# Transformer layer with windowed attention, feed-forward blocks and a delta-rule scan

A Trainium2 kernel in raw Bass, and a series of changes to it. Each change is traced through the code, then its result is given.

The kernel walks over eight token blocks of 128. Each `body(t)` overlaps attention of block n = t + 1 with the scan and gated part of block t, and prepares block t + 2. Attention runs 32 units per block, eight per group, in two passes: `scores_max` feeds the row maxima in `mx`, which are split into bf16 pieces, transposed into `max_bank`, copied to `m_rows` and loaded by DMA into `q_stack`; `scores` then computes the shifted scores for the exponential. Stacks live in a ring of three slots, and the vector engine meets its attention work at numbered steps held in `MAX_AT`, `PIECES_AT`, `OUT_AT` and `FRONT_AT`. Each engine has its own instruction stream, and counted semaphores order them.

## The inputs

The reference program's inputs, by name, type and shape:

~~~text
L0_attn_a_x: float32 [2, 1024, 256]
L0_attn_a_Wq: float32 [256, 256]
L0_attn_a_Wk: float32 [256, 256]
L0_attn_a_Wv: float32 [256, 256]
L0_attn_a_Wo: float32 [256, 256]
L0_attn_b_attn_norm_w: float32 [256]
L0_attn_b_Wq: float32 [256, 256]
L0_attn_b_Wk: float32 [256, 256]
L0_attn_b_Wv: float32 [256, 256]
L0_attn_b_conv_q: float32 [256, 4]
L0_attn_b_conv_k: float32 [256, 4]
L0_attn_b_conv_v: float32 [256, 4]
L0_attn_b_Wbeta: float32 [32, 256]
L0_attn_b_out_norm_w: float32 [256]
L0_attn_b_Wout: float32 [256, 256]
L0_attn_b_mlp_norm_w: float32 [256]
L0_attn_b_Wgate: float32 [704, 256]
L0_attn_b_Wup: float32 [704, 256]
L0_attn_b_Wdown: float32 [256, 704]
L0_ffn_w_up_q: int32 [1024, 256]
L0_ffn_w_up_scale: float32 [1024, 4]
L0_ffn_b_up: float32 [1024]
L0_ffn_w_up_lora_a: float32 [256, 16]
L0_ffn_w_up_lora_b: float32 [16, 1024]
L0_ffn_w_down_q: int32 [256, 1024]
L0_ffn_w_down_scale: float32 [256, 16]
L0_ffn_b_down: float32 [256]
L0_ffn_w_down_lora_a: float32 [1024, 16]
L0_ffn_w_down_lora_b: float32 [16, 256]
~~~

## The kernel

This version passes the check below. Parts that the changes do not touch are left out, as marked.

~~~python
import concourse.bass as bass
from concourse import mybir
from contextlib import ExitStack
F32 = mybir.dt.float32
BF16 = mybir.dt.bfloat16
I32 = mybir.dt.int32
ACT = mybir.ActivationFunctionType
ALU = mybir.AluOpType
AX = mybir.AxisListType
B, T, D = 2, 1024, 256
H, DK = 32, 8
W = 128
NB = T // W
BT = B * W
KT = D // 128
HH = D // 128
HPH = H // HH
FF = 1024
FT = FF // 128
RANK = 16
QBLK = 64
INTER = 704
IT = (INTER + 127) // 128
TAPS = 4
C = 4
NC_ = W // C
VH = 2
VR = DK // VH
PAIRS_K = [(i, j) for j in range(C - 1) for i in range(j + 1, C)]
KV = DK + VR
PAIRS_Q = [(i, j) for i in range(C) for j in range(i + 1)]
NPK, NPQ = len(PAIRS_K), len(PAIRS_Q)
PIECE_PAIRS = [(0, 0), (0, 1), (1, 0), (1, 1), (0, 2), (2, 0)]
SROWS = DK * len(PIECE_PAIRS)
MROW = SROWS
PADROW = SROWS + 3
BIG = 1e30
LOG_EXP_SET = "natural_log_exp_and_others"
LN_EPS, RMS_EPS, L2_MIN2 = 1e-5, 1e-6, 1e-24
HALF = FT // 2
SUB = 32
SPAN = W + SUB
VE = DK + 1
RING = 3
STEP = 3
AHEAD = 3
PASS1 = [(0, s) for s in range(13, 21)] + [(1, s) for s in range(24, 32)]
DONE_EARLY = 3
HOLD_AT = 10
NEXT_AT = {"rstd": 3, "turn": 6, "queries": 8, "keys": 9, "second": 11, "third": 13}
TURN_AT = 22
UPG = HPH // 2
NG = B * HH
def layer_program(nc, a):
    with ExitStack() as ctx:
        def sb(name, shape, dt=F32):
            return ctx.enter_context(nc.sbuf_tensor(name, shape, dt))
        def sem(name):
            return ctx.enter_context(nc.semaphore(name))
        q_pieces = nc.dram_tensor("q_pieces", (NB, 3, HH, 128, B, W), BF16, kind="Internal").ap()
        k_pieces = nc.dram_tensor("k_pieces", (3, HH, 128, B, W + T), BF16, kind="Internal").ap()
        lane_q = nc.dram_tensor("lane_q", (B, HH, 128, W), F32, kind="Internal").ap()
        lane_k = nc.dram_tensor("lane_k", (B, HH, 128, W), F32, kind="Internal").ap()
        lane_v = nc.dram_tensor("lane_v", (B, HH, 128, W), F32, kind="Internal").ap()
        lane_o = nc.dram_tensor("lane_o", (B, HH, 128, W), F32, kind="Internal").ap()
        ident = sb("ident", [128, 128])
        ones = sb("ones", [128, 128])
        head_sum = sb("head_sum", [128, 128])
        to_lanes = sb("to_lanes", [128, B * HH, 128])
# ... lines 70 to 115 left out
        tok_next = sqk[:, 0].rearrange("p (b d) -> p b d", b=B)
        q_stack = sb("q_stack", [128, RING, HPH, W], BF16)
        k_stack = sb("k_stack", [128, RING, HPH, 2 * W], BF16)
        v_ext = sb("v_ext", [128, B, 2, H, VE])
        mx = sb("mx", [128, NG, HPH])
        nmx = sb("nmx", [128, HPH])
        mpieces = sb("mpieces", [128, NG, 3, HPH], BF16)
        m_rows = sb("m_rows", [3 * HPH, 2, W], BF16)
        probs = sb("probs", [128, 2, 2 * 2 * W])
        tri_mask_f = probs[:, 0, 0:2 * W]
        edge_mask_f = probs[:, 0, 2 * W:2 * W + 2 * SUB]
        sq = probs[:, 1, 0:D]
        o_rows = tok_c[:].rearrange("p b d -> p (b d)")
        rden = sb("rden", [128, HPH])
        raw = sb("raw", [128, 3, HH, B, TAPS - 1 + W])
        prodk = hid[:].rearrange("p a b -> p (a b)").rearrange("p (h b q c) -> p h b q c", h=HH, b=B, q=NPK + NPQ)
# ... lines 132 to 149 left out
        bank = [ctx.enter_context(nc.psum_tensor(f"bank{i}", [128, 512], F32)) for i in range(8)]
# ... lines 151 to 172 left out
        tok_next_ready = sem("tok_next_ready")
        turned_next = sem("turned_next")
        feat_next = sem("feat_next")
        vars_ready = sem("vars_ready")
        rstd_ready = sem("rstd_ready")
        tok_ready = sem("tok_ready")
        turned = sem("turned")
        feat_ready = sem("feat_ready")
        qkv_done = sem("qkv_done")
        piece1 = sem("piece1")
        rest1 = sem("rest1")
        rest2 = sem("rest2")
        nident_ready = sem("nident_ready")
        piece2 = sem("piece2")
        piece3 = sem("piece3")
        v_done = sem("v_done")
        pieces_out = sem("pieces_out")
        stacks_in = [sem(f"stacks_in{r}") for r in range(RING)]
        pad_in = [sem(f"pad_in{r}") for r in range(RING)]
        stack_init = sem("stack_init")
        sq_rstd = sem("sq_rstd")
        scores1 = sem("scores1")
        max_done = sem("max_done")
        mpieces_ready = sem("mpieces_ready")
        m_turned = sem("m_turned")
        m_copied = sem("m_copied")
        m_in = [sem(f"m_in{r}") for r in range(RING)]
        scores2 = sem("scores2")
        exp_done = sem("exp_done")
        pv_done = sem("pv_done")
        o_copied = sem("o_copied")
        o_turned = sem("o_turned")
        o_scaled = sem("o_scaled")
        wo_done = sem("wo_done")
        x1_ready = sem("x1_ready")
        x1b_ready = sem("x1b_ready")
        hid_done = sem("hid_done")
# ... lines 210 to 261 left out
        N_UNITS = B * H // 2
        STACK_DMAS = 2 * len(PIECE_PAIRS) + 1
        x_v = a["x"].rearrange("b (n p) d -> n p b d", p=W)
        out_v = a["out"].rearrange("b (n p) d -> n p b d", p=W)
        plain = [
            (wo_a[:], a["wo_a"].rearrange("(k p) n -> p k n", p=128)),
            (b_up[:], a["b_up"]),
            (b_dn[:], a["b_dn"].broadcast_to([128, D])),
            (conv_w[:], a["conv_w"]),
            (wqkv_b[:], a["wqkv_b"].rearrange("(k p) n -> p k n", p=128)),
# ... lines 272 to 291 left out
        def terms_of(engine, cs, steps=range(C)):
            qc = q_l[:].rearrange("p k (c i) -> p i c k", i=C)
            n_c = cs.stop - cs.start
            for i in steps:
                for v in range(VR):
                    engine.tensor_tensor(out_terms[:, v, :, i, 0:DK], state[:, cs, v, :, C], qc[:, i, cs, :], ALU.mult)
                last = engine.tensor_tensor(
                    out_terms[:, :, :, i, DK:DK + C],
                    mm_[:, i, :, cs].rearrange("p j (o c) -> p o c j", o=1).broadcast_to([128, VR, n_c, C]),
                    u_l[:, cs].rearrange("p c v j -> p v c j"), ALU.mult)
            return last
        def slot(n, g):
            return (n * NG + g) % RING
        def turns(n, g):
            return (n * NG + g) // RING + 1
        @block.sync
        def _(sp):
            def load_x(n):
                if n >= 2:
                    sp.wait_ge(tm_ready, n - 1)
                sp.dma_start(x_next, x_v[n:n + 1].rearrange("n p b d -> (n p) b d")).then_inc(x_loaded, 16)
            def load_residual(n):
                sp.wait_ge(x_used, n + 1)
                sp.dma_start(x_in[:], x_v[n:n + 1].rearrange("n p b d -> (n p) b d")).then_inc(x_again, 16)
            def load_stacks(n, g):
                b, hh = divmod(g, HH)
                r = slot(n, g)
                sp.dma_start(q_stack[MROW:MROW + 3, r], a["zero_rows"]).then_inc(stacks_in[r], 16)
                for at, (i, j) in enumerate(PIECE_PAIRS):
                    rows = slice(at * DK, (at + 1) * DK)
                    sp.dma_start(q_stack[rows, r], q_pieces[n:n + 1, i, hh, :, b, :].rearrange(
                        "n (h d) t -> d (n h) t", d=DK)).then_inc(stacks_in[r], 16)
                    sp.dma_start(k_stack[rows, r], k_pieces[j, hh, :, b, n * W:n * W + 2 * W].rearrange(
                        "(h d) t -> d h t", d=DK)).then_inc(stacks_in[r], 16)
            def load_pad(n, r):
                sp.dma_start(k_stack[PADROW:PADROW + 1, r],
                             a["pad_row"][:, n * W:(n + 2) * W].rearrange("a (o t) -> a o t", o=1)
                             .broadcast_to([1, HPH, 2 * W])).then_inc(pad_in[r], 16)
            def next_stacks(n, g):
                sp.wait_ge(scores2, (n * NG + g - RING + 1) * UPG)
                load_stacks(n, g)
                if n == 1 and g < RING:
                    load_pad(1, slot(n, g))
            def pieces_to_dram(n):
                sp.wait_ge(piece3, n * 2 + 2)
                for p in range(3):
                    sp.dma_start(q_pieces[n:n + 1, p].rearrange("n h p b t -> p (n h) b t"),
                                 pieces[:, 0, p, :].rearrange("p (h b t) -> p h b t", h=HH, b=B)
                                 ).then_inc(pieces_out, 16)
                    for hh in range(HH):
                        sp.dma_start(k_pieces[p, hh, :, :, n * W + W:n * W + 2 * W],
                                     pieces[:, 1, p, hh * BT:(hh + 1) * BT].rearrange("p (b t) -> p b t", b=B)
                                     ).then_inc(pieces_out, 16)
            def load_max(n, g):
                sp.wait_ge(m_copied, n * NG + g + 1)
                for j in range(3):
                    sp.dma_start(q_stack[MROW + j:MROW + j + 1, slot(n, g)], m_rows[j * HPH:(j + 1) * HPH, g % 2, :]
                                 ).then_inc(m_in[slot(n, g)], 16)
            def outputs_out(n):
                sp.wait_ge(o_ready, n + 1)
                sp.dma_start(lane_o.rearrange("b hh (h v) t -> (b hh h) (v t)", v=VR),
                             o_l.rearrange("p v c i -> p (v c i)")).then_inc(o_out, 16)
            def outputs_in(n):
                sp.wait_ge(o_out, n * 16 + 16)
                for hh in range(HH):
                    sp.dma_start(o_t[:, hh], lane_o[:, hh].rearrange("b p t -> p b t")).then_inc(o_in, 16)
            def to_lanes_dma(n, after_c):
# ... lines 359 to 368 left out
                for src, dst in ((lane_q, q_l), (lane_k, k_l)):
                    sp.dma_start(dst[:].rearrange("p k t -> p (k t)"),
                                 src.rearrange("b hh (h o d) t -> (b hh h) o (d t)", o=1, d=DK)
                                 .broadcast_to([B * H, VH, DK * W])).then_inc(lanes_in, 16)
                sp.dma_start(v_l[:].rearrange("p k t -> p (k t)"),
                             lane_v.rearrange("b hh (h v) t -> (b hh h) (v t)", v=VR)).then_inc(lanes_in, 16)
            def body(t, scan=True, following=True, front=True):
                n = t + 1
                if following:
                    next_stacks(n, 3)
                if front:
                    pieces_to_dram(t + 2)
                    sp.wait_ge(pieces_out, (t + 2) * 144 + 144)
                    next_stacks(t + 2, 0)
                if following:
                    load_max(n, 3)
                if front:
                    next_stacks(t + 2, 1)
                    next_stacks(t + 2, 2)
                    load_max(t + 2, 0)
                    load_max(t + 2, 1)
                if scan:
                    outputs_out(t)
                    outputs_in(t)
                if front:
                    load_max(t + 2, 2)
                    load_residual(t + 2)
                if following:
                    to_lanes_dma(n, scan)
                if t + 3 < NB:
                    load_x(t + 3)
                if scan:
                    sp.wait_ge(out_ready, t + 1)
                    sp.dma_start(out_v[t:t + 1].rearrange("n p b d -> (n p) b d"), z_c[:]
                                 ).then_inc(out_stored, 16)
# ... lines 404 to 421 left out
            sp.wait_ge(stack_init, 2)
            for g in range(RING):
                load_stacks(0, g)
                load_pad(0, g)
# ... lines 426 to 436 left out
        def _(pool):
# ... lines 438 to 452 left out
            def first_terms(n):
                pool.wait_ge(scanned, n + 1)
                terms_of(pool, slice(0, NC_ // 2)).then_inc(terms_ready, 1)
# ... lines 456 to 461 left out
            def residual(n):
                pool.wait_ge(y_ready, n + 1)
                pool.tensor_tensor(x2_c[:], x2_c[:], z_c[:], ALU.add).then_inc(xy_ready, 1)
# ... lines 465 to 476 left out
            def values_til(n):
                pool.wait_ge(tm_ready, n + 1)
                pool.tensor_copy(first[:, :, :, :, DK], til[:, :, :, DK:KV].rearrange("p c i v -> p c v i")
                                 ).then_inc(til_ready, 1)
            def body(t, scan=True, following=True):
                nonlocal steps
                steps = 0
                if scan:
                    first_terms(t)
                if following:
                    ffn_bias(t + 1)
                if scan:
                    residual(t)
                    ffn_bias_c(t)
                if following:
                    pair_rows(t + 1)
                    values_til(t + 1)
                pool.sem_clear(gstep)
# ... lines 495 to 500 left out
        def _(act):
# ... lines 502 to 507 left out
            for half in range(128 // QBLK):
                rows = slice(half * QBLK, (half + 1) * QBLK)
                for scales, name, tiles in ((s_up, "s_up", KT), (s_dn, "s_dn", FT)):
                    src = a[name].rearrange("(k h) n -> h k n", h=128 // QBLK)[half:half + 1]
                    act.dma_start(scales[rows].rearrange("p (k n) -> p k n", k=tiles),
                                  src.broadcast_to([QBLK, tiles, src.shape[2]])).then_inc(quant_in, 16)
            for dst, src in [(lora_a_up, a["lora_a_up"]), (lora_b_dn, a["lora_b_dn"]),
                             (lora_b_up, a["lora_b_up"]), (lora_a_dn, a["lora_a_dn"])]:
# ... lines 516 to 522 left out
            def rsqrt(dst, src, tmp, e, scale):
                done(act.activation(tmp, src, ACT.Ln, bias=eps[:, e:e + 1], scale=scale))
                return act.activation(dst, tmp, ACT.Exp, scale=-0.5)
            def norm_next(n):
                act.wait_ge(vars_next, n + 1)
                rsqrt(rstd[:], mv[:, :, 1], lnv[:], 0, 1.0).then_inc(rstd_next, 1)
            def turn_next(n):
                act.wait_ge(turned_next, n + 1)
                act.copy(feat_c[:].rearrange("p k b t -> p (k b t)"), bank[7][:]).then_inc(feat_next, 1)
            def norm_a(n, k):
                act.wait_ge(vars_ready, n * 2 + k)
                rsqrt(rstd[:], mv[:, :, 1], lnv[:], 0, 1.0).then_inc(rstd_ready, 1)
            def turn_a(n, k):
                act.wait_ge(turned, n * 3 + k)
                act.copy(feat[:].rearrange("p k b t -> p (k b t)"), bank[0][:]).then_inc(feat_ready, 1)
            def turn_c(n, k):
                act.wait_ge(turned_c, n * 2 + k)
                act.copy(feat_c[:].rearrange("p k b t -> p (k b t)"), bank[7][:]).then_inc(feat_c_ready, 1)
# ... lines 541 to 545 left out
            def piece_first(n, s, after_p):
                act.wait_ge(qkv_done, n * 3 + s + 1)
                if after_p and s == 0:
                    act.wait_ge(lanes_out, (n - 1) * 96)
                    act.wait_ge(prod_ready, (n - 1) * HH)
                act.copy(pieces[:, s, 0], bank[6 + s][:]).then_inc(piece1, 1)
            def piece_second(n, s):
                act.wait_ge(rest1, n * 2 + s + 1)
                act.copy(pieces[:, s, 1], bank[6 + s][:]).then_inc(piece2, 1)
            def piece_third(n, s):
                act.wait_ge(rest2, n * 2 + s + 1)
                act.copy(pieces[:, s, 2], bank[6 + s][:]).then_inc(piece3, 1)
            def values_out(n):
                act.wait_ge(qkv_done, n * 3 + 3)
                for b in range(B):
                    last = act.copy(v_ext[:, b, 1, :, 0:DK],
                                    bank[6][:, b * D:(b + 1) * D].rearrange("p (h d) -> p h d", d=DK))
                last.then_inc(v_done, 1)
            def max_rows(n, g):
                act.wait_ge(m_turned, n * NG + g + 1)
                if n * NG + g >= 2:
                    act.wait_ge(m_in[slot(n, g - 2)], turns(n, g - 2) * 48)
                act.copy(m_rows[:, g % 2], max_bank[0:3 * HPH, 0:W]).then_inc(m_copied, 1)
            def exp_of(n, u):
                act.wait_ge(scores2, n * N_UNITS + u + 1)
                act.activation(probs[:, u % 2], score_bank[u % 2][:], ACT.Exp,
                               scale=float(DK) ** -0.5).then_inc(exp_done, 1)
            def out_rows(n, g):
                act.wait_ge(pv_done, n * NG + g + 1)
                if g:
                    act.wait_ge(o_turned, n * NG + g)
                act.copy(o_rows, bank[5][:]).then_inc(o_copied, 1)
            def attention(n, after_c, front):
                for u in range(N_UNITS):
                    exp_of(n, u)
                    if u == HOLD_AT and after_c:
                        hold(n - 1)
                    if front:
                        if u == NEXT_AT["rstd"]:
                            norm_next(n + 1)
                        if u == NEXT_AT["turn"]:
                            turn_next(n + 1)
                        if u == NEXT_AT["queries"]:
                            piece_first(n + 1, 0, after_c)
                        if u == NEXT_AT["keys"]:
                            piece_first(n + 1, 1, after_c)
                        for s in range(2):
                            if u == NEXT_AT["second"] + s:
                                piece_second(n + 1, s)
                            if u == NEXT_AT["third"] + s:
                                piece_third(n + 1, s)
                    if u == TURN_AT:
                        max_rows(n, 3)
                    if u and u % UPG == 0:
                        out_rows(n, u // UPG - 1)
                out_rows(n, NG - 1)
                done(act.copy(v_ext[:, :, 0, :, 0:DK], v_ext[:, :, 1, :, 0:DK]))
                turn_a(n, 1)
                if front:
                    max_rows(n + 1, 0)
                    values_out(n + 1)
                    max_rows(n + 1, 1)
            def ffn_start(n):
                norm_a(n, 1)
                turn_a(n, 2)
            def ffn(n, lo, hi):
                for i in range(lo, hi):
                    act.wait_ge(hid_done, n * FT + i + 1)
                    act.activation(hid[:, i, :], bank[1 + i % 2][:, 0:BT], ACT.Relu,
                                   bias=b_up[:, i:i + 1]).then_inc(hid_ready, 1)
# ... lines 616 to 625 left out
            def beta_exp_of(n):
                act.wait_ge(projb_done, n * 4 + 1)
                act.activation(beta_l[:], bank[4][:, 0:W], ACT.Exp, scale=-1.0).then_inc(beta_exp, 1)
# ... lines 629 to 647 left out
            def pairs_out(n):
                act.wait_ge(pairs_done, n + 1)
                act.copy(pair_l.rearrange("p a c -> p (a c)"), bank[3][:]).then_inc(pairs_copied, 1)
            def output_squares(n):
                act.wait_ge(o_in, n * 32 + 32)
                act.activation(o_n, o_t, ACT.Square).then_inc(osq_ready, 1)
            def output_rstd(n):
                act.wait_ge(oss_done, n + 1)
                rsqrt(rs_o[:], bank[6][:, 0:BT], rs_o[:], 1, 1.0 / D).then_inc(ors_ready, 1)
# ... lines 657 to 671 left out
            def norm_c(n):
                act.wait_ge(var_c_ready, n + 1)
                rsqrt(rstd_c[:], mv_c[:, :, 1], lnv_c[:], 0, 1.0).then_inc(rstd_c_ready, 1)
            def ffn_c(n, lo, hi):
                for i in range(lo, hi):
# ... lines 677 to 679 left out
                    act.activation(hid_c[:, i % HALF, :], bank[6 + i % 2][:, 0:BT], ACT.Relu,
                                   bias=b_up[:, i:i + 1]).then_inc(hid_c_ready, 1)
            def body(t, scan=True, following=True, front=True):
                nonlocal steps
                steps = 0
                n = t + 1
                if scan and not following:
                    hold(t)
                if following:
                    attention(n, scan, front)
                    ffn_start(n)
                    ffn(n, 0, FT)
                if following:
                    norms_z(n)
                    turn_a(n, 3)
                    beta_exp_of(n)
                    raw_of(n, 0)
                    raw_of(n, 1)
                if front:
                    max_rows(t + 2, 2)
                if following:
                    raw_of(n, 2)
                if scan:
                    output_squares(t)
                    output_rstd(t)
                    y_norm(t)
                if scan:
                    turn_c(t, 1)
                if following:
                    silu_twice(n, 0)
                if scan:
                    gate_of(t, 0)
                if following:
                    silu_twice(n, 1)
                if scan:
                    gate_of(t, 1)
                if following:
                    silu_twice(n, 2)
                if scan:
                    for i in range(2, IT):
                        gate_of(t, i)
                nc.scalar.preload_act_table_set(LOG_EXP_SET)
                if following:
                    l2_norms(n)
                if scan:
                    norm_c(t)
                if following:
                    pairs_out(n)
                if scan:
                    turn_c(t, 2)
                    ffn_c(t, 0, FT)
                act.sem_clear(astep)
# ... lines 732 to 734 left out
            for s in range(2):
                piece_first(0, s, False)
            for s in range(2):
                piece_second(0, s)
            for s in range(2):
                piece_third(0, s)
            act.wait_ge(zeroed, 6)
            values_out(0)
            act.wait_ge(weights_in, 16 * (len(plain) + IT))
            for g in range(DONE_EARLY):
                max_rows(0, g)
            act.sem_clear(astep)
            body(-1, scan=False)
            for t in range(NB - 2):
                body(t)
            body(NB - 2, front=False)
            body(NB - 1, following=False, front=False)
        MAX_AT = {4 * AHEAD + STEP * s + STEP - 1: (dn, (DONE_EARLY * UPG + at) % N_UNITS) for at, (dn, s) in enumerate(PASS1)}
        PIECES_AT = {4 * AHEAD + STEP * 21 + k: (0, 3, k) for k in range(4)}
        OUT_AT = {4 * AHEAD + STEP * s + 1: g for g, s in enumerate((11, 19, 27))}
        FRONT_AT = {4 * AHEAD + STEP * s: what for s, what in ((1, "vars"), (3, "apply"))}
        CUTS = (4 * AHEAD + STEP * N_UNITS) // 4, 28, 29, NC_
        @block.vector
        def _(dve):
            steps = 0
            def mark(ins):
                nonlocal steps
                steps += 1
                ins.then_inc(vstep, 1)
                return steps
            def done(ins):
                dve.wait_ge(vstep, mark(ins))
            def flat(x):
                return x[:].rearrange("p b d -> p (b d)")
            def variance(src, st, m_v, ready):
                for b in range(B):
                    last = dve.bn_stats(st[:, b], src[:, b])
# ... lines 772 to 781 left out
            def normalise(src, dst, st, m_v, rs, ready, rs_sem, rs_count):
                variance(src, st, m_v, ready)
                return subtract_scale(src, dst, m_v, rs, rs_sem, rs_count)
            def norm_next_vars(n):
                dve.wait_ge(x_loaded, n * 16 + 16)
                variance(x_next, stats, mv, vars_next)
            def norm_next_apply(n):
                subtract_scale(x_next, tok_next, mv, rstd, rstd_next, n + 1).then_inc(tok_next_ready, 1)
# ... lines 790 to 808 left out
            def max_pieces(n, g):
                before = None
                for step in range(4):
                    before = max_piece(n, g, step, before)
            def out_scale(n, g):
                b, hh = divmod(g, HH)
                dve.wait_ge(o_turned, n * NG + g + 1)
                ov = bank[0][:].rearrange("p (h e) -> p h e", e=32)
                done(dve.reciprocal(rden[:], ov[:, :, DK]))
                dve.tensor_tensor(
                    tok[:, b, hh * 128:(hh + 1) * 128].rearrange("p (h d) -> p h d", d=DK), ov[:, :, 0:DK],
                    rden[:].rearrange("p (h o) -> p h o", o=1).broadcast_to([128, HPH, DK]),
                    ALU.mult).then_inc(o_scaled, 1)
            def first_residual(n):
# ... lines 823 to 827 left out
            def first_apply(n):
                subtract_scale(x1, tok, mv, rstd, rstd_ready, n * 2 + 1).then_inc(tok_ready, 1)
# ... lines 830 to 837 left out
            def z_of(n):
                subtract_scale(x2, z, mv, rstd, rstd_ready, n * 2 + 2).then_inc(z_ready, 1)
            def convolve(n, s, front):
                dve.wait_ge(raw_ready, n * 3 + s + 1)
                if front and s == 0:
                    dve.wait_ge(pieces_out, n * 144 + 288)
                for tap in range(TAPS):
# ... lines 845 to 856 left out
            def keep_taps():
                dve.tensor_copy(raw[:, :, :, :, 0:TAPS - 1].rearrange("p s h b t -> p (s h b) t"),
                                raw[:, :, :, :, W:W + TAPS - 1].rearrange("p s h b t -> p (s h b) t"))
# ... lines 860 to 867 left out
            def products(n, hh):
# ... lines 869 to 873 left out
                for j in range(C - 1):
                    m = C - 1 - j
                    last = dve.tensor_tensor(prodk[:, hh, :, at:at + m, :], kk[:, :, j + 1:C],
                                             kk[:, :, j:j + 1].broadcast_to([128, B, m, NC_]), ALU.mult)
                    at += m
                for i in range(C):
                    m = i + 1
                    last = dve.tensor_tensor(prodk[:, hh, :, at:at + m, :], kk[:, :, 0:m],
                                             qq[:, :, i:i + 1].broadcast_to([128, B, m, NC_]), ALU.mult)
                    at += m
                last.then_inc(prod_ready, 1)
            def til_first(n):
                dve.wait_ge(lanes_in, n * 48 + 48)
                dve.wait_ge(beta_ready, n + 1)
                for src, width, lo in ((k_l, DK, 0), (v_l, VR, DK)):
                    last = dve.scalar_tensor_tensor(
                        out=til[:, :, :, lo:lo + width].rearrange("p c i k -> p k (c i)"), in0=src[:], scalar=-1.0,
                        in1=beta_l[:].rearrange("p (o t) -> p o t", o=1).broadcast_to([128, width, W]),
                        op0=ALU.mult, op1=ALU.mult)
                mark(last)
# ... lines 894 to 904 left out
            def til_column(n, j):
                m = C - 1 - j
                at = PAIRS_K.index((j + 1, j))
                g = pair_l[:, at:at + m, :].rearrange("p i (c o) -> p c i o", o=1).broadcast_to([128, NC_, m, KV])
                done(dve.tensor_tensor(tmp_til[:, :, 0:m], g, til[:, :, j:j + 1].broadcast_to([128, NC_, m, KV]), ALU.mult))
                last = dve.tensor_tensor(til[:, :, j + 1:C], til[:, :, j + 1:C], tmp_til[:, :, 0:m], ALU.add)
                if j == C - 2:
# ... lines 912 to 965 left out
            def reduce_terms(half):
                cs = slice(half * NC_ // 2, (half + 1) * NC_ // 2)
                return dve.tensor_reduce(o_l[:, :, cs], out_terms, AX.X, ALU.add)
# ... lines 969 to 973 left out
            def second_outputs(terms):
                dve.wait_ge(vstep, terms)
                reduce_terms(1).then_inc(o_ready, 1)
# ... lines 977 to 984 left out
            def y_of(n):
                dve.wait_ge(wout_done, n + 1)
                dve.wait_ge(held, n + 1)
                dve.tensor_tensor(flat(z_c), bank[6][:], flat(z_c), ALU.add).then_inc(y_ready, 1)
# ... lines 989 to 1002 left out
            def third_apply(n):
                subtract_scale(z_c, tok_c, mv_c, rstd_c, rstd_c_ready, n * 2 + 2).then_inc(tok_c_ready, 1)
            def result(n):
# ... lines 1006 to 1009 left out
                last.then_inc(out_ready, 1)
            def body(t, has_scan=True, following=True, front=True):
                nonlocal steps
                steps = 0
# ... lines 1014 to 1087 left out
                if following:
                    til_first(n)
                    pair_scale(n)
                    for j in range(C - 1):
                        til_column(n, j)
                    scan(n, 0, AHEAD, False, False)
                if has_scan:
                    result(t)
# ... lines 1096 to 1142 left out
        def _(pe):
            f = feat[:].rearrange("p k b t -> p k (b t)")
            fc = feat_c[:].rearrange("p k b t -> p k (b t)")
            def turn(src, dst_bank):
                for k in range(KT):
# ... lines 1148 to 1155 left out
            def turn_next(n):
                pe.wait_ge(tok_next_ready, n + 1)
                turn(tok_next, bank[7]).then_inc(turned_next, 1)
            def turn_c(n, k):
                pe.wait_ge(tok_c_ready, n * 2 + k)
                turn(tok_c, bank[7]).then_inc(turned_c, 1)
            def to_tokens(dst, src, w, tiles):
                for b in range(B):
                    for k, m in tiles:
                        last = pe.matmul(dst[:, b * D:(b + 1) * D], src[0:m, k, b * W:(b + 1) * W],
                                         w[0:m, k, :], start=(k == 0), stop=(k == tiles[-1][0]))
                return last
            def to_tokens_c(w, tiles, final):
                for b in range(B):
                    for k, m in tiles:
                        last = pe.matmul(bank[5][:, b * D:(b + 1) * D], hid_c[0:m, k % HALF, b * W:(b + 1) * W],
                                         w[0:m, k, :], start=(b == 0 and k == 0), stop=(k == final),
                                         skip_group_check=True)
                return last
            def queries_keys(n, s):
                if s == 0:
                    pe.wait_ge(feat_next, n + 1)
                for hh in range(HH):
                    for k in range(KT):
                        last = pe.matmul(bank[6 + s][:, hh * BT:(hh + 1) * BT],
                                         wqkv_a[:, k, s * D + hh * 128:s * D + (hh + 1) * 128],
                                         fc[:, k], start=(hh == 0 and k == 0), stop=(k == KT - 1),
                                         skip_group_check=True)
                last.then_inc(qkv_done, 1)
            def leave_out(n, s, j, piece, rest):
                pe.wait_ge(piece, n * 2 + s + 1)
                pe.matmul(bank[6 + s][:], nidentb[:], pieces[:, s, j], start=False, stop=True,
                          skip_group_check=True).then_inc(rest, 1)
            def values_in(n, b):
                for k in range(KT):
                    last = pe.matmul(bank[6][:, b * D:(b + 1) * D], feat_c[:, k, b, :],
                                     wqkv_a[:, k, 2 * D:3 * D], start=(k == 0), stop=(k == KT - 1))
                if b == B - 1:
                    last.then_inc(qkv_done, 1)
            def scores_max(n, u):
                g, v = divmod(u, UPG)
                r = slot(n, g)
                if v == 0:
                    pe.wait_ge(stacks_in[r], turns(n, g) * 16 * STACK_DMAS)
                    if n == 0 and g < RING:
                        pe.wait_ge(pad_in[r], 16)
                    elif n == 1 and g < RING:
                        pe.wait_ge(pad_in[r], 32)
                    if g == DONE_EARLY and n:
                        pe.wait_ge(rn_ready, n * 2)
                if n or u >= 2:
                    pe.wait_ge(max_done, n * N_UNITS + u - 1)
                pb = bank[1 + u % 2][:, 0:2 * SPAN]
                edges = pb.rearrange("p (h k) -> p h k", h=2)
                for e in range(2):
                    pe.matmul(edges[:, :, e * W:e * W + SUB], identb[:],
                              edge_mask[:, e * SUB:(e + 1) * SUB].rearrange("p (o s) -> p o s", o=1)
                              .broadcast_to([128, 2, SUB]), start=(e == 0), stop=False, skip_group_check=True)
                for hp in range(2):
                    for s in range(W // SUB):
                        last = pe.matmul(pb[s * SUB:(s + 1) * SUB, hp * SPAN:(hp + 1) * SPAN],
                                         q_stack[:, r, 2 * v + hp, s * SUB:(s + 1) * SUB],
                                         k_stack[:, r, 2 * v + hp, s * SUB:s * SUB + SPAN],
                                         start=False, stop=True, skip_group_check=True)
                last.then_inc(scores1, 1)
            def turn_max(n, g):
                pe.wait_ge(mpieces_ready, n * NG + g + 1)
                if n or g:
                    pe.wait_ge(m_copied, n * NG + g)
                if g == DONE_EARLY and n + 1 < NB:
                    pe.wait_ge(piece3, n * 2 + 4)
                pe.transpose(max_bank[0:3 * HPH, 0:W], mpieces[:, g].rearrange("p j h -> p (j h)"),
                             identb[:]).then_inc(m_turned, 1)
            def scores(n, u):
                g, v = divmod(u, UPG)
                r = slot(n, g)
                if u == 0 and n:
                    pe.wait_ge(pairs_copied, n)
                if v == 0:
                    pe.wait_ge(m_in[r], turns(n, g) * 48)
                if u >= 2 or n:
                    pe.wait_ge(exp_done, n * N_UNITS + u - 1)
                pb = score_bank[u % 2]
                pe.matmul(pb[:], identb[:], tri_mask[:].rearrange("p (o t) -> p o t", o=1)
                          .broadcast_to([128, 2, 2 * W]), start=True, stop=False, skip_group_check=True)
                for hp in range(2):
                    for kb in range(2):
                        at = (hp * 2 + kb) * W
                        last = pe.matmul(pb[:, at:at + W], k_stack[:, r, 2 * v + hp, kb * W:(kb + 1) * W],
                                         q_stack[:, r, 2 * v + hp, :], start=False, stop=True,
                                         skip_group_check=True)
                last.then_inc(scores2, 1)
            def values(n, u):
                g, v = divmod(u, UPG)
                pe.wait_ge(exp_done, n * N_UNITS + u + 1)
                if v == 0 and g:
                    pe.wait_ge(o_copied, n * NG + g)
                for hp in range(2):
                    b, h = divmod(2 * u + hp, H)
                    row, col = 32 * (h % 4), (h % HPH) // 4 * W
                    for kb in range(2):
                        last = pe.matmul(bank[5][row:row + VE, col:col + W], v_ext[:, b, kb, h, :],
# ... lines 1258 to 1261 left out
            def turn_out(n, g):
                pe.wait_ge(o_copied, n * NG + g + 1)
                if g:
                    pe.wait_ge(o_scaled, n * NG + g)
                for j in range(4):
                    last = pe.transpose(bank[0][:, j * W:(j + 1) * W], o_rows[:, j * W:(j + 1) * W], ident[:])
                last.then_inc(o_turned, 1)
            def attention(n, after_c, front):
                first = {s: (dn, (DONE_EARLY * UPG + at) % N_UNITS) for at, (dn, s) in enumerate(PASS1)}
                pe.wait_ge(v_done, n + 1)
                for u in range(N_UNITS + 1):
                    dn, v = first.get(u, (2, 0))
                    if dn == 0 or dn == 1 and front:
                        scores_max(n + dn, v)
                    if u < N_UNITS:
                        scores(n, u)
                    if front:
# ... lines 1279 to 1284 left out
                        for s in range(2):
                            if u == NEXT_AT["second"] - 1 + s:
                                leave_out(n + 1, s, 0, piece1, rest1)
                            if u == NEXT_AT["third"] - 1 + s:
                                leave_out(n + 1, s, 1, piece2, rest2)
                    if u == TURN_AT:
                        turn_max(n, 3)
                    if u == 1 and n > 1:
                        pe.wait_ge(out_ready, n - 1)
                    if u:
                        values(n, u - 1)
                    if u > UPG and u % UPG == 2:
                        turn_out(n, u // UPG - 1)
                if front:
                    for v in range(UPG, UPG + 4):
                        scores_max(n + 1, v)
                turn_out(n, NG - 1)
                if front:
                    for v in range(UPG + 4, UPG + 6):
# ... lines 1304 to 1329 left out
            def ffn_down(n):
                pe.wait_ge(hid_ready, n * FT + FT)
                to_tokens(bank[3], hid, w_dn, [(k, 128) for k in range(FT)]).then_inc(ffn_done, 1)
# ... lines 1333 to 1340 left out
            def delta_in(n, front):
                for s in range(3):
                    if s == 2 and front:
                        turn_max(n + 1, 2)
                    for hh in range(HH):
# ... lines 1346 to 1350 left out
            def square_sums(n):
                for s in range(2):
                    pe.wait_ge(raw_ready, n * 3 + s + 1)
                    pe.wait_ge(sq_ready, n * 2 + s + 1)
                    pe.matmul(bank[1 + s][:], head_sum[:], sqk[:, s], start=True, stop=True).then_inc(ss_done, 1)
            def pairs(n):
                pe.wait_ge(raw_ready, n * 3 + 3)
                for hh in range(HH):
                    pe.wait_ge(prod_ready, n * HH + hh + 1)
                    for b in range(B):
                        g = b * HH + hh
                        last = pe.matmul(bank[3][:], to_lanes[:, g], prodk[:, hh, b].rearrange("p a c -> p (a c)"),
                                         start=(hh == 0 and b == 0), stop=(hh == HH - 1 and b == B - 1))
                last.then_inc(pairs_done, 1)
            def output_sums(n, front):
                pe.wait_ge(osq_ready, n + 1)
                if front:
                    pe.wait_ge(v_done, n + 3)
                    pe.wait_ge(m_copied, (n + 2) * NG + DONE_EARLY)
                for hh in range(HH):
                    last = pe.matmul(bank[6][:, 0:BT], ones[:], o_n[:, hh].rearrange("p b t -> p (b t)"),
# ... lines 1372 to 1410 left out
            def ffn_c_down(n, half):
                pe.wait_ge(hid_c_ready, n * FT + (half + 1) * HALF)
                to_tokens_c(w_dn, [(k, 128) for k in range(half * HALF, (half + 1) * HALF)], FT - 1
                            ).then_inc((ffn_c_half, ffn_c_done)[half], 1)
            def body(t, scan=True, following=True, front=True):
                n = t + 1
                if following:
                    attention(n, scan, front)
                    ffn_up(n, 0, HALF, front)
                    ffn_up(n, HALF, FT, front)
                    ffn_down(n)
                if front:
                    for v in range(2 * UPG, DONE_EARLY * UPG):
                        scores_max(t + 2, v)
                if following:
                    turn_a(n, 3)
                    beta_in(n, front)
                    delta_in(n, front)
                if scan:
                    output_sums(t, front)
                    output_product(t)
                if scan:
                    turn_c(t, 1)
                    for i in range(IT):
                        gate_up(t, i)
                if following:
                    square_sums(n)
                if scan:
                    mlp_down(t, 0, following)
                    mlp_down(t, 1, following)
                if following:
                    pairs(n)
                if scan:
                    turn_c(t, 2)
                    ffn_c_up(t, 0, HALF + 2)
                    ffn_c_down(t, 0)
                    ffn_c_up(t, HALF + 2, FT)
                    ffn_c_down(t, 1)
# ... lines 1449 to 1483 left out
def kernel(**inputs):
# ... lines 1485 to 1528 left out
    ar["eps"] = np.tile(np.array([[LN_EPS, RMS_EPS, -L2_MIN2, L2_MIN2, 1, -1]], np.float32), (128, 1))
# ... lines 1530 to 1535 left out
    for name, v in ar.items():
        v = np.ascontiguousarray(v)
        arrays[f"in_{name}"] = v
        aps[name] = nc.dram_tensor(f"in_{name}", v.shape, mybir.dt.from_np(v.dtype), kind="ExternalInput").ap()
    aps["out"] = nc.dram_tensor("out_x", (B, T, D), F32, kind="ExternalOutput").ap()
# ... lines 1541 to 1544 left out
~~~

## The check

Each version is built for the chip and then run in the instruction-level simulator with its race detector on. The run must end, and the outputs must be finite and agree with the reference within bounds. A version can fail by a data race (a PSUM bank conflict among them), a semaphore race, a deadlock, NaN or inf, wrong values, a read of memory that it has not written, or a refusal by the build. The simulator fills memory that was never written with NaN and refuses most reads of bytes that still belong to an earlier tile.

## Change 1, to the kernel above

~~~diff
--- before.py
+++ after.py
@@ -750,7 +750,7 @@
             body(NB - 2, front=False)
             body(NB - 1, following=False, front=False)
         MAX_AT = {4 * AHEAD + STEP * s + STEP - 1: (dn, (DONE_EARLY * UPG + at) % N_UNITS) for at, (dn, s) in enumerate(PASS1)}
-        PIECES_AT = {4 * AHEAD + STEP * 21 + k: (0, 3, k) for k in range(4)}
+        PIECES_AT = {4 * AHEAD + STEP * 23 + k: (0, 3, k) for k in range(4)}
         OUT_AT = {4 * AHEAD + STEP * s + 1: g for g, s in enumerate((11, 19, 27))}
         FRONT_AT = {4 * AHEAD + STEP * s: what for s, what in ((1, "vars"), (3, "apply"))}
         CUTS = (4 * AHEAD + STEP * N_UNITS) // 4, 28, 29, NC_
~~~

The change moves the four `PIECES_AT` steps, at which the vector engine runs `max_piece` for group 3, from the 21st to the 23rd multiple of `STEP` past `4 * AHEAD`. Two things are to be checked: whether the vector engine reaches those steps without waiting on tensor work queued behind `turn_max(n, 3)`, and whether the new keys follow every group 3 maximum in `MAX_AT` and share no step with another entry.

`turn_max(n, 3)` stands at unit 22 of the tensor loop and waits for `mpieces_ready` at 4n + 4. The new keys are 12 + 69 + k, steps 81 to 84. In front of them, the steps that use tensor results are the group 3 maxima at 12 + 3s + 2 for s = 13 to 20, fed by `scores_max` at units 13 to 20, and `OUT_AT` steps 46 and 70, fed by `turn_out` at units 10 and 18. All these units come before 22. The first steps fed from behind `turn_max` are 86, from `scores_max(n + 1, 0)` at unit 24, and 94, from `turn_out(n, 2)` at unit 26. Both lie past 84, so no circle forms.

`MAX_AT` holds 53 to 74 in threes for group 3 and 86 to 107 for the next block. `OUT_AT` holds 46, 70 and 94, and `FRONT_AT` holds 15 and 21. Steps 81 to 84 are in none of them, they follow the last group 3 maximum at 74, and 84 is below the key 107 already in use.

Verdict: it passes the check.

Result: the version passed the check.

## Change 2, to the kernel above

~~~diff
--- before.py
+++ after.py
@@ -44,7 +44,7 @@
 RING = 3
 STEP = 3
 AHEAD = 3
-PASS1 = [(0, s) for s in range(13, 21)] + [(1, s) for s in range(24, 32)]
+PASS1 = [(0, s) for s in range(15, 23)] + [(1, s) for s in range(24, 32)]
 DONE_EARLY = 3
 HOLD_AT = 10
 NEXT_AT = {"rstd": 3, "turn": 6, "queries": 8, "keys": 9, "second": 11, "third": 13}
~~~

The change shifts the first eight entries of `PASS1`, which place the group 3 calls of `scores_max` and their maxima, from units 13 to 20 to units 15 to 22. Two things are to be checked: whether every group 3 maximum is in `mx` before the `PIECES_AT` steps read it, and whether `turn_max(n, 3)` can complete before `scores` of unit 24 waits on `m_in`.

The eight group 3 maxima move to steps 12 + 3s + 2 for s = 15 to 22, which are 59 to 80; `PIECES_AT` stays at 75 to 78. Before step 75 of block 0, 24 maxima of groups 0 to 2 and six of group 3 exist, so `max_done` stands at 30. Units 30 and 31 have steps 77 and 80. In the passing kernel step 74 writes the last maximum and step 75 reads `mx`; the vector page of the Trainium skill says that the drain after a vector instruction does not make such a same-engine read safe and that AWS's compiler treats it as needing a semaphore, so the pieces stand behind a wait for the group's maxima, 32 here. Increments 31 and 32 are queued behind that wait on the same in-order vector queue.

The tensor engine does issue `scores_max(0, 31)` at unit 22, since it needs only `max_done` 30. It then stops in `turn_max(0, 3)` on `mpieces_ready` 4. `max_rows(0, 3)` waits for `m_turned` 4 and `load_max(0, 3)` for `m_copied` 4. `scores(0, 24)` is never reached, and nothing else can release the vector engine.

Verdict: it deadlocks.

Result: the version deadlocked.

~~~text
DeadlockException: Deadlock detected!
simulate(): machine quiescent with 17 timeline(s) still parked — deadlock:
  core 0 I-1374: parked on SemWait { wait: SyncWait { sync_type: semaphore, id: 148, ant_name: Some("m_turned"), wait_mode: sem_ge_imm, wait_value: Some(4), wait_reg: None }, receive_overhead_ns: 4 }
  core 0 I-195: parked on SemWait { wait: SyncWait { sync_type: semaphore, id: 149, ant_name: Some("m_copied"), wait_mode: sem_ge_imm, wait_value: Some(4), wait_reg: None }, receive_overhead_ns: 0 }
  core 0 I-3487: parked on SemWait { wait: SyncWait { sync_type: semaphore, id: 146, ant_name: Some("max_done"), wait_mode: sem_ge_imm, wait_value: Some(32), wait_reg: None }, receive_overhead_ns: 7 }
[cut]
~~~

## Change 3, on top of change 1

~~~diff
--- before.py
+++ after.py
@@ -44,11 +44,11 @@
 RING = 3
 STEP = 3
 AHEAD = 3
-PASS1 = [(0, s) for s in range(13, 21)] + [(1, s) for s in range(24, 32)]
+PASS1 = [(0, s) for s in range(15, 23)] + [(1, s) for s in range(24, 32)]
 DONE_EARLY = 3
 HOLD_AT = 10
 NEXT_AT = {"rstd": 3, "turn": 6, "queries": 8, "keys": 9, "second": 11, "third": 13}
-TURN_AT = 22
+TURN_AT = 23
 UPG = HPH // 2
 NG = B * HH
 def layer_program(nc, a):
@@ -188,7 +188,7 @@
         v_done = sem("v_done")
         pieces_out = sem("pieces_out")
         stacks_in = [sem(f"stacks_in{r}") for r in range(RING)]
-        pad_in = [sem(f"pad_in{r}") for r in range(RING)]
+        pad_in = sem("pad_in")
         stack_init = sem("stack_init")
         sq_rstd = sem("sq_rstd")
         scores1 = sem("scores1")
@@ -326,7 +326,7 @@
             def load_pad(n, r):
                 sp.dma_start(k_stack[PADROW:PADROW + 1, r],
                              a["pad_row"][:, n * W:(n + 2) * W].rearrange("a (o t) -> a o t", o=1)
-                             .broadcast_to([1, HPH, 2 * W])).then_inc(pad_in[r], 16)
+                             .broadcast_to([1, HPH, 2 * W])).then_inc(pad_in, 16)
             def next_stacks(n, g):
                 sp.wait_ge(scores2, (n * NG + g - RING + 1) * UPG)
                 load_stacks(n, g)
@@ -594,7 +594,7 @@
                                 piece_second(n + 1, s)
                             if u == NEXT_AT["third"] + s:
                                 piece_third(n + 1, s)
-                    if u == TURN_AT:
+                    if u == TURN_AT + 1:
                         max_rows(n, 3)
                     if u and u % UPG == 0:
                         out_rows(n, u // UPG - 1)
@@ -1179,8 +1179,7 @@
                     for k in range(KT):
                         last = pe.matmul(bank[6 + s][:, hh * BT:(hh + 1) * BT],
                                          wqkv_a[:, k, s * D + hh * 128:s * D + (hh + 1) * 128],
-                                         fc[:, k], start=(hh == 0 and k == 0), stop=(k == KT - 1),
-                                         skip_group_check=True)
+                                         fc[:, k], start=(k == 0), stop=(k == KT - 1))
                 last.then_inc(qkv_done, 1)
             def leave_out(n, s, j, piece, rest):
                 pe.wait_ge(piece, n * 2 + s + 1)
@@ -1197,10 +1196,10 @@
                 r = slot(n, g)
                 if v == 0:
                     pe.wait_ge(stacks_in[r], turns(n, g) * 16 * STACK_DMAS)
-                    if n == 0 and g < RING:
-                        pe.wait_ge(pad_in[r], 16)
+                    if n == 0:
+                        pe.wait_ge(pad_in, 16 * RING)
                     elif n == 1 and g < RING:
-                        pe.wait_ge(pad_in[r], 32)
+                        pe.wait_ge(pad_in, 16 * (RING + g + 1))
                     if g == DONE_EARLY and n:
                         pe.wait_ge(rn_ready, n * 2)
                 if n or u >= 2:
~~~

The change shifts `PASS1`, `TURN_AT` and the scalar `max_rows(n, 3)`, merges `pad_in` into one semaphore, and sets `start` at `k == 0` for each `hh` in `queries_keys`. Two things are to be checked: whether `max_rows(n, 3)` precedes any scalar wait that depends on its own copy, and whether `leave_out` accumulates onto both `hh` halves of `bank[6 + s]`.

With `TURN_AT` at 23, `max_rows(n, 3)` stands at `u == TURN_AT + 1`, unit 24, and every unit begins with `exp_of(n, u)`. In block 0, `exp_of(0, 24)` waits for `scores2` at 25, which `scores(0, 24)` gives. That unit has v = 0 in group 3; `slot(0, 3)` is 0 and `turns(0, 3)` is 2, so it waits for `m_in[0]` at 96. Group 0 gave 48. The other 48 come from `load_max(0, 3)`, which waits for `m_copied` at 4, and the fourth increment is the copy in `max_rows(0, 3)`. The Trainium skill's PSUM page calls the scalar queue strict FIFO, so that copy stays behind `exp_of(0, 24)`. The circle is closed.

In `queries_keys`, the two `hh` halves share one 2 KiB bank. The `start` for `hh` = 1 clears the written bits of columns 0 to 255 too, so `leave_out` overwrites that half instead of adding. This second fault raises no error and would show only in the final comparison, which the stopped run never reaches.

Verdict: it deadlocks.

Result: the version deadlocked.

~~~text
DeadlockException: Deadlock detected!
simulate(): machine quiescent with 18 timeline(s) still parked — deadlock:
  core 0 I-1376: parked on SemWait { wait: SyncWait { sync_type: semaphore, id: 151, ant_name: Some("scores2"), wait_mode: sem_ge_imm, wait_value: Some(25), wait_reg: None }, receive_overhead_ns: 8 }
  core 0 I-1378: parked on DeviceAcquire { device: Engine { engine: Activation, component: WAIT_STAGE }, role: OTHER, parts: DeviceParts { mask: 65535, mode: 0 } }
  core 0 I-195: parked on SemWait { wait: SyncWait { sync_type: semaphore, id: 147, ant_name: Some("m_copied"), wait_mode: sem_ge_imm, wait_value: Some(4), wait_reg: None }, receive_overhead_ns: 0 }
[cut]
~~~

## Change 4, to the kernel above

~~~diff
--- before.py
+++ after.py
@@ -594,7 +594,7 @@
                                 piece_second(n + 1, s)
                             if u == NEXT_AT["third"] + s:
                                 piece_third(n + 1, s)
-                    if u == TURN_AT:
+                    if u == TURN_AT + 1:
                         max_rows(n, 3)
                     if u and u % UPG == 0:
                         out_rows(n, u // UPG - 1)
~~~

The change makes the scalar engine call `max_rows(n, 3)` at unit `TURN_AT + 1`, while the tensor engine keeps `turn_max(n, 3)` at `TURN_AT`. Two things are to be checked: whether no tensor write reuses `max_bank` between the transpose and the later copy, and whether `max_rows(n, 3)` precedes any scalar wait on scores that need the `m_in` load it feeds.

After `turn_max(n, 3)` at unit 22, the tensor engine can run until `scores(n, 24)`, which waits for the 48 counts on `m_in[r]` from `load_max(n, 3)`, itself behind `m_copied`. Four tensor steps of the printed code fall in between: `values(n, 21)`, `scores(n, 23)`, `values(n, 22)` and, with `front`, `scores_max(n + 1, 0)`. They write `bank[5]`, `score_bank[1]` and `bank[1]`. In the unedited kernel they are equally unordered with the copy: the most `exp_done` any of them needs is 32n + 23, given by `exp_of(n, 22)` ahead of `max_rows`. That kernel passes with the race detector on, so none of them touches `max_bank`. The edit admits no fifth write.

At unit 23 the scalar engine first runs `exp_of(n, 23)`, which needs `scores2` at 32n + 24. Unit 23 has v = 7 in group 2, and `scores` waits on `m_in` only at v = 0, so no group 3 load is needed. `exp_of(n, 24)`, the first that needs one, comes after `max_rows(n, 3)`. The copy is reached and releases the load.

Verdict: it passes the check.

Result: the version passed the check.

## Change 5, to the kernel above

~~~diff
--- before.py
+++ after.py
@@ -48,7 +48,7 @@
 DONE_EARLY = 3
 HOLD_AT = 10
 NEXT_AT = {"rstd": 3, "turn": 6, "queries": 8, "keys": 9, "second": 11, "third": 13}
-TURN_AT = 22
+TURN_AT = 23
 UPG = HPH // 2
 NG = B * HH
 def layer_program(nc, a):
~~~

The change raises `TURN_AT` from 22 to 23, so `turn_max(n, 3)` on the tensor engine and `max_rows(n, 3)` on the scalar engine both run one unit later. Two things are to be checked: whether the transpose, copy and `load_max` for group 3 can all complete before `scores` of unit 24 needs `m_in`, and whether `max_bank` is free of other use from the transpose until the copy.

At unit 23 the tensor engine issues `scores(n, 23)` and then `turn_max(n, 3)`. Its pieces come at vector steps 75 to 78, after maxima fed by units 13 to 20. The scalar engine runs `exp_of(n, 23)`, which needs `scores2` at 32n + 24, already issued ahead of the transpose, and then `max_rows(n, 3)`. Its guard on `m_in[slot(n, 1)]` is the count that `scores(n, 8)` waited for. The copy releases `load_max(n, 3)`; in front of it in this body the sync engine needs only `scores2` at 32n + 8 and, with `front`, `scores2` at 32n + 16, `piece3` at 2n + 4 and its own stores. Its 48 counts meet `scores(n, 24)`, so the chain is acyclic.

The transpose keeps its waits for `m_copied` at 4n + 3 and for `piece3`. Between it and the copy, of the printed tensor steps only `values(n, 22)` and `scores_max(n + 1, 0)` can write, to `bank[5]` and `bank[1]`; everything later stands behind `scores(n, 24)`. Neither waits for the copy in the unedited kernel, which passes the race detector, so neither touches `max_bank`.

Verdict: it passes the check.

Result: the version passed the check.
